# Gated delta-rule attention and block-quantised gated feed-forward layer, post-norm

A Trainium2 kernel in raw Bass, and a series of changes to it. Each change is traced through the code, then its result is given.

The kernel splits the 4096 positions into 32 tiles of 128, and `turns` pipelines them: in one turn, stage A prepares tile t + 1, stage B runs the delta rule on tile t, and stage C does the norms and the feed-forward of tile t - 1. Every engine but SP walks the same `SCHEDULE` list, with a `Fori` loop of 15 double turns between straight-line turns. The eight PSUM banks form three rings, `RA`, `RB` and `RC`, whose `filled` and `emptied` semaphores count fills by TensorE and reads by ScalarE or VectorE. A `Tally` turns a tile number and a count within the tile into a semaphore threshold, `t * per + n`, plus a `base` where setup has already raised that semaphore. A setup block loads, transposes and quantises the weights and clears the state buffers before the pipeline starts.

## The inputs

The reference program's inputs, by name, type and shape:

~~~text
L0_attn_x: float32 [2, 4096, 256]
L0_attn_W_qkvz: float32 [256, 4096]
L0_attn_W_ba: float32 [256, 16]
L0_attn_conv_w: float32 [3072, 1, 4]
L0_attn_dt_bias: float32 [8]
L0_attn_A_log: float32 [8]
L0_attn_norm_weight: float32 [128]
L0_attn_W_out: float32 [1024, 256]
L0_ffn_w_gate: float32 [704, 256]
L0_ffn_w_up: float32 [704, 256]
L0_ffn_w_down: float32 [256, 704]
~~~

## The kernel

This version passes the check below. Parts that the changes do not touch are left out, as marked.

~~~python
from contextlib import ExitStack
import concourse.bass as bass
from concourse import mybir
F32 = mybir.dt.float32
I32 = mybir.dt.int32
ALU = mybir.AluOpType
ACT = mybir.ActivationFunctionType
AX = mybir.AxisListType
P = 128
NB = 2
T = 4096
C = 256
CB = C // P
H = 8
D = 128
HD = 4 * D
TAPS = 4
HALO = TAPS - 1
I = 704
IH = I // 2
IT = (I + P - 1) // P
ILAST = I - (IT - 1) * P
QB = 16
NT = T // P
U = NB * H
G = 4
NG = H // G
S32 = 32
NQ = P // S32
L2_EPS = 1e-6
RMS_EPS = 1e-6
LN_EPS = 1e-5
ROUND = 1.5 * 2.0 ** 22
TIE_DOWN = 1.0 + 2.0 ** -22
RAW = 4
SQ = 4
GATE_STEPS = 19
LEVELS = [2, 4, 8, 16]
CONST = {"ident": (0, P), "upper": (P, P), "strict": (2 * P, P), "first": (3 * P, S32)}
for _n, _s in enumerate(LEVELS):
    CONST[f"level{_s}"] = (3 * P + S32 * (_n + 1), S32)
CONST_COLS = 3 * P + S32 * (len(LEVELS) + 1)
# ... lines 43 to 46 left out
    def put(name, a):
        at, n = CONST[name]
        out[:, at:at + n] = a
# ... lines 50 to 58 left out
A_FIRST = [("xT",)]
# ... lines 60 to 66 left out
A_SMALL = [("ba",), ("gsum",)] + [("decay", g) for g in range(NB * NG)]
A_V = []
# ... lines 69 to 73 left out
A_Z = [("z", b, n) for b in range(NB) for n in range(NG)]
A_ORDER = [x for x in A_FIRST + A_SMALL + A_V + A_Z if x[0] != "act"]
B_HALF = ([("kt", g) for g in range(NG)] + [("vt", g) for g in range(NG)] + [("kq", n) for n in range(H // 2)]
# ... lines 77 to 81 left out
C_ORDER = [("xqT", b) for b in range(NB)] + [x for b in range(NB) for x in
                                             [("gate", b, 0), ("up", b, 0), ("gate", b, 1), ("up", b, 1),
                                              ("hqT", b, 0), ("hqT", b, 1), ("down", b)]]
A_FILL = {x: n for n, x in enumerate(A_ORDER)}
B_FILL = {(b,) + x: b * len(B_HALF) + n for b in range(NB) for n, x in enumerate(B_HALF)}
C_FILL = {x: n for n, x in enumerate(C_ORDER)}
def schedule():
    early = [("A",) + x for x in A_FIRST]
    c = [("C", "ln"), ("C", "x1"), ("C", "quant_x"), ("C", "xqT")]
    for b in range(NB):
        c += [("C", "gu", b), ("C", "quant_h", b), ("C", "hqT", b), ("C", "down", b)]
    c += [("C", "ln2"), ("C", "out")]
    fill0 = early[:1]
    rest = early[1:]
    while rest or c:
        fill0 += c[:1]
        c = c[1:]
        fill0 += rest[:2]
        rest = rest[2:]
    fill1 = [("A",) + x for x in A_SMALL + A_V]
    late = [("A",) + x for x in A_Z]
    out = []
    for b, fillers in ((0, fill0), (1, fill1)):
        todo = list(fillers)
        def put(n):
            out.extend(todo[:n])
            del todo[:n]
        def steps(*names):
            out.extend(("B", x[0], b) + x[1:] for x in names)
        rate = 2 if b == 0 else 1
        steps(("ec",), ("kt", 0))
        if b == 0:
            put(1)
        steps(("kt", 1), ("vt", 0), ("vt", 1))
        if b == 0:
            put(2)
        steps(("kq", 0), ("kq", 1), ("kq", 2), ("kq", 3), ("first",))
        put(2 * rate)
        steps(("P", 2), ("ks", 0))
        put(rate)
        steps(("XX", 2), ("qs", 0))
        put(rate)
        steps(("P", 4), ("ks", 1))
        put(rate)
        steps(("XX", 4), ("qs", 1))
        put(rate)
        for s in (8, 16):
            steps(("P", s))
            put(rate)
            steps(("XX", s))
            put(rate)
        for x in ("P32", "X32", "P64", "X64"):
            steps((x,))
            put(rate)
        steps(("y", 0), ("y", 1))
        put(1)
        steps(("o", 0), ("o", 1), ("ds", 0), ("ds", 1), ("norm",))
        put(len(todo))
        steps(("gated",))
        if b == 1:
            out.extend(late[:2])
        steps(("hT", 0), ("hT", 1))
        if b == 1:
            out.extend(late[2:])
        steps(("proj",))
    return out
SCHEDULE = schedule()
class Tally:
    def __init__(self, sem, per, base=0):
        self.sem, self.per, self.base = sem, per, base
    def wait(self, eng, t, n):
        if isinstance(t, int):
            if t * self.per + n > 0:
                eng.wait_ge(self.sem, t * self.per + n + self.base)
        else:
            eng.wait_ge(self.sem, t * self.per + (n + self.base))
class Ring:
    def __init__(self, tiles, filled, emptied, fills, order, base=0):
        self.tiles, self.order = tiles, order
        n = len(tiles)
        assert fills % n == 0
        self.filled = [Tally(s, fills // n) for s in filled]
        self.emptied = [Tally(s, fills // n, base) for s in emptied]
    def place(self, key):
        i = self.order[key]
        return i % len(self.tiles), i // len(self.tiles)
    def bank(self, key):
        bank, _ = self.place(key)
        return self.tiles[bank], self.filled[bank].sem
    def to_fill(self, pe, t, key):
        bank, k = self.place(key)
        self.emptied[bank].wait(pe, t, k)
        return self.tiles[bank], self.filled[bank].sem
    def to_read(self, eng, t, key):
        bank, k = self.place(key)
        self.filled[bank].wait(eng, t, k + 1)
        return self.tiles[bank], self.emptied[bank].sem
    def read(self, t, key):
        bank, k = self.place(key)
        return self.emptied[bank], t, k + 1
    def room(self, t, key):
        bank, k = self.place(key)
        return self.emptied[bank], t, k
    def wait_read(self, eng, t, key):
        bank, k = self.place(key)
        self.emptied[bank].wait(eng, t, k + 1)
def post_ln_delta_ffn(nc, x, W_qkvz, W_ba, conv_w, dt_bias, A_log, norm_weight, W_out, w_gate, w_up, w_down, consts, out):
    with ExitStack() as ctx:
        def sb(name, shape, dt=F32):
            return ctx.enter_context(nc.sbuf_tensor(name, shape, dt))
        def sem(name):
            return ctx.enter_context(nc.semaphore(name))
# ... lines 194 to 205 left out
        def const(name):
            at, n = CONST[name]
            return cst[:, at:at + n]
# ... lines 209 to 223 left out
        E = sb("E", [P, U, P])
# ... lines 225 to 228 left out
        MA = sb("MA", [P, H, 2, P])
# ... lines 230 to 233 left out
        XX = sb("XX", [P, 2, H, S32])
        W = sb("W", [P, H, S32])
        W64 = sb("W64", [P, H, 2 * S32])
        X64 = sb("X64", [2 * S32, H, 2 * S32])
        XTF = sb("XTF", [P, H, P])
        S = sb("S", [P, U, D])
# ... lines 240 to 242 left out
        x1pre = sb("x1pre", [P, NB, C])
        stats = sb("stats", [P, NB, 6])
        mv = sb("mv", [P, NB, 2])
        var = sb("var", [P, NB])
        rstd = sb("rstd", [P, NB])
        x1 = sb("x1", [P, NB, C])
        amax = sb("amax", [P, 3, I // QB])
        qy = sb("qy", [P, I])
        qm = sb("qm", [P, I])
        xqT = sb("xqT", [P, CB, NB, P])
        sg = sb("sg", [P, 2, IH])
        hh = sb("hh", [P, I])
        hqT = sb("hqT", [P, IT, P])
        banks = [ctx.enter_context(nc.psum_tensor(f"bank{i}", [P, 512], F32)) for i in range(8)]
        filled = [sem(f"filled{i}") for i in range(8)]
        emptied = [sem(f"emptied{i}") for i in range(8)]
        RA = Ring(banks[0:3], filled[0:3], emptied[0:3], len(A_ORDER), A_FILL)
        RB = Ring(banks[3:6], filled[3:6], emptied[3:6], NB * len(B_HALF), B_FILL)
        RC = Ring(banks[6:8], filled[6:8], emptied[6:8], len(C_ORDER), C_FILL, base=1)
        def tally(name, per):
            return Tally(sem(name), per)
        x_loaded = [tally(f"x_loaded{i}", 8) for i in range(2)]
        conv_done = tally("conv_done", 3 * HALO * H)
        silu_done = tally("silu_done", 3 * H)
        sq_done = tally("sq_done", 2 * H)
        gate_step = tally("gate_step", GATE_STEPS)
        gate_exp = tally("gate_exp", 2)
        gm_ready = tally("gm_ready", NB * NG)
        egn_ready = tally("egn_ready", 1)
        E_ready = tally("E_ready", NB * NG)
        rk_ready = tally("rk_ready", 1)
        nk_ready = tally("nk_ready", 1)
        cc_ready = tally("cc_ready", 1)
        Ec_ready = tally("Ec_ready", NB * NG)
        diag_ready = tally("diag_ready", NB)
        first_T = tally("first_T", NB * NQ)
        first_X = tally("first_X", NB)
        msq_ready = tally("msq_ready", U)
        mqe_ready = tally("mqe_ready", NB)
        ff_ready = tally("ff_ready", NB)
        gated = tally("gated", U)
        ln_step = tally("ln_step", 2 * (2 * NB + 1))
        rstd_ready = tally("rstd_ready", 2)
        x1_ready = tally("x1_ready", NB)
        quant = tally("quant", 10 * (1 + NB))
        out_ready = tally("out_ready", NB)
        stored = Tally(sem("stored"), 16, base=1)
        waited = sem("waited")
        def turns(eng, body):
            body(-1, 1, True, False, False)
            body(0, 0, True, True, False)
            with eng.Fori(0, (NT - 2) // 2) as i:
                body(i * 2 + 1, 1, True, True, True)
                body(i * 2 + 2, 0, True, True, True)
            body(NT - 1, (NT - 1) % 2, False, True, True)
            body(NT, NT % 2, False, False, True)
        def bc(ap, shape, axis=2):
            return ap.unsqueeze(axis).broadcast_to(shape)
        def wait_apart(eng, *needs):
            most = {}
            for tally, t, n in needs:
                most[tally] = max(n, most.get(tally, n))
            *others, last = most.items()
            t = needs[0][1]
            for tally, n in others:
                tally.wait(eng, t, n)
            tally, n = last
            assert not isinstance(t, int) or t * tally.per + n > 0
            eng.wait_ge(tally.sem, t * tally.per + (n + tally.base)).then_inc(waited, 1)
        def view(a):
            return a.rearrange("p (b h) -> p b h", b=NB)
        def quantise(dve, step, src, y, m, scale, cols, dst):
            n = cols // QB
            def blocks(a):
                return a.rearrange("p (n q) -> p n q", q=QB)
            def wide(k):
                return bc(scale[:, k, 0:n], [P, n, QB])
            step(dve.tensor_reduce(scale[:, 0, 0:n], blocks(src), AX.X, ALU.max, apply_absolute_value=True))
            step(dve.tensor_scalar(scale[:, 0, 0:n], scale[:, 0, 0:n], 1.0 / 6.0, 1e-12, ALU.mult, ALU.max))
            step(dve.tensor_scalar(scale[:, 1, 0:n], scale[:, 0, 0:n], TIE_DOWN, None, ALU.mult))
            step(dve.reciprocal(scale[:, 2, 0:n], scale[:, 1, 0:n]))
            step(dve.tensor_tensor(blocks(y), blocks(src), wide(2), ALU.mult))
            step(dve.tensor_scalar(m.bitcast(I32), y.bitcast(I32), 0x7F800000, None, ALU.bitwise_and))
            step(dve.tensor_scalar(m, m, 1.0, ROUND, ALU.max, ALU.mult))
            step(dve.tensor_tensor(y, y, m, ALU.add))
            step(dve.tensor_tensor(y, y, m, ALU.subtract))
            step(dve.tensor_tensor(blocks(dst), blocks(y), wide(0), ALU.mult))
# ... lines 330 to 336 left out
        WT = 2 * IT * C
        CH = WT // 2
# ... lines 339 to 344 left out
        with nc.Block() as block:
            @block.sync
            def _(sp):
                sp.wait_ge(w_zeroed, 1)
                for w, src in enumerate((w_gate, w_up)):
                    sp.dma_start(wgt[:, w, 0:IT - 1, :], src[0:(IT - 1) * P, :].rearrange("(i p) c -> p i c", p=P)).then_inc(w_loaded, 16)
                    sp.dma_start(wgt[0:ILAST, w, IT - 1, :], src[(IT - 1) * P:I, :]).then_inc(w_loaded, 16)
                sp.dma_start(wdt, w_down.rearrange("(k p) i -> p k i", p=P)).then_inc(w_loaded, 16)
                sp.dma_start(cst[:, :], consts).then_inc(w_loaded, 16)
                sp.dma_start(wo[:, :, :], W_out.rearrange("(h d) c -> d h c", d=D)).then_inc(w_loaded, 16)
                sp.dma_start(nw[:, :], norm_weight.rearrange("(d o) -> d o", o=1)).then_inc(w_loaded, 16)
                sp.dma_start(dtb[:, :], dt_bias.partition_broadcast(P)).then_inc(w_loaded, 16)
                sp.dma_start(nega[:, :], A_log.partition_broadcast(P)).then_inc(w_loaded, 16)
                sp.dma_start(cw[:, :, :], conv_w.rearrange("(j p) o k -> p j (o k)", p=P)).then_inc(w_loaded, 16)
                sp.dma_start(wba[:, :, :], W_ba.rearrange("(k p) n -> p k n", p=P)).then_inc(w_loaded, 16)
                for k in range(CB):
                    sp.dma_start(wq[:, k, :], W_qkvz[k * P:(k + 1) * P, :]).then_inc(w_loaded, 16)
                sp.dma_start(half_pow[0:1, 0, 0:1], consts[0:1, 0:1]).then_inc(w_loaded, 16)
                sp.wait_ge(w_loaded, 16 * n_loads)
            @block.gpsimd
            def _(pool):
                pool.memset(S[:, :, :], 0.0).then_inc(stored.sem, 1)
                pool.memset(XTF[:, :, :], 0.0).then_inc(RC.emptied[0].sem, 1)
                pool.memset(X64[:, :, :], 0.0).then_inc(RC.emptied[1].sem, 1)
                pool.memset(xT[:, :, :, :, :], 0.0)
                pool.memset(ones[:, :], 1.0)
                pool.wait_ge(w_loaded, 16 * n_loads)
                pool.memset(half_pow[:, 0, :], 0.5)
                pool.memset(half_pow[:, 1, :], -0.5)
            @block.vector
            def _(dve):
                dve.memset(wgt[:, :, IT - 1, :], 0.0).then_inc(w_zeroed, 1)
                count = [0]
                def step(ins):
                    count[0] += 1
                    ins.then_inc(set_step, 1)
                    dve.wait_ge(set_step, count[0])
                dve.wait_ge(w_loaded, 16 * n_loads)
                dve.wait_ge(set_exp, 1)
                step(dve.tensor_scalar(nega[:, :], nega[:, :], -1.0, None, ALU.mult))
                step(dve.tensor_scalar(wo[:, :, :], wo[:, :, :], nw[:, 0:1], None, ALU.mult))
                for c in range(2):
                    cols = wtmp[:, c * CH:(c + 1) * CH]
                    quantise(dve, step, cols, wy, wm[:, 0:CH], wscale, CH, cols)
                cols = wtmp[:, WT:WT + 2 * I]
                quantise(dve, step, cols, wy[:, 0:2 * I], wm[:, 0:2 * I], wscale, 2 * I, cols)
                assert count[0] == 32
                n = 0
                for b in range(7):
                    dve.wait_ge(w_turned, b + 1)
                    if b < 6:
                        w, i0 = b // 3, 2 * (b % 3)
                        for i in range(i0, i0 + 2):
                            rows = P if i < IT - 1 else ILAST
                            dve.tensor_copy(wgu[:, :, w * I + i * P:w * I + i * P + rows],
                                            banks[b][:, (i - i0) * 256:(i - i0 + 1) * 256]
                                            .rearrange("p (k r) -> p k r", k=CB)[:, :, 0:rows])
                dve.tensor_copy(wd[:, 0:2, :], banks[6][:, :].rearrange("p (i c) -> p i c", i=2)).then_inc(w_copied, 1)
                dve.wait_ge(w_turned, 8)
                dve.tensor_copy(wd[:, 2:4, :], banks[7][:, :].rearrange("p (i c) -> p i c", i=2)).then_inc(w_copied, 1)
                dve.wait_ge(w_turned, 9)
                dve.tensor_copy(wd[:, 4, :], banks[6][:, 0:256])
                dve.tensor_copy(wd[0:ILAST, 5, :], banks[6][0:ILAST, 256:512])
            @block.scalar
            def _(act):
                act.wait_ge(w_loaded, 16 * n_loads)
                act.activation(nega[:, :], nega[:, :], ACT.Exp).then_inc(set_exp, 1)
            @block.tensor
            def _(pe):
                pe.wait_ge(set_step, 32)
                for b in range(6):
                    w, i0 = b // 3, 2 * (b % 3)
                    for i in range(i0, i0 + 2):
                        for k in range(CB):
                            at = (i - i0) * 256 + k * P
                            last = pe.transpose(banks[b][:, at:at + P], wgt[:, w, i, k * P:(k + 1) * P], ident)
                    last.then_inc(w_turned, 1)
                for b in range(3):
                    if b == 2:
                        pe.wait_ge(w_copied, 1)
                    for i in range(2 * b, 2 * b + 2):
                        n = P if i < IT - 1 else ILAST
                        for k in range(CB):
                            at = (i - 2 * b) * 256 + k * P
                            last = pe.transpose(banks[6 + b % 2][0:n, at:at + P], wdt[:, k, i * P:i * P + n], ident)
                    last.then_inc(w_turned, 1)
# ... lines 431 to 434 left out
        def _(sp):
            def body(t, par, a, b, c):
                if a:
                    if not (isinstance(t, int) and t < 1):
                        RB.wait_read(sp, t - 1, (NB - 1, "proj"))
                    src = xr[t + 1] if isinstance(t, int) else xr[bass.ds(t + 1, 1)].rearrange("o p b c -> (o p) b c")
                    sp.dma_start(xin[:, 1 - par, :, :], src).then_inc(x_loaded[1 - par].sem, 16)
                if c:
                    out_ready.wait(sp, t - 1, NB)
                    dst = outr[t - 1] if isinstance(t, int) else outr[bass.ds(t - 1, 1)].rearrange("o p b c -> (o p) b c")
                    sp.dma_start(dst, x1[:, :, :]).then_inc(stored.sem, 16)
            turns(sp, body)
            stored.wait(sp, NT - 1, 16)
        @block.tensor
        def _(pe):
            def stage_a(t, par, step):
# ... lines 451 to 458 left out
                elif kind == "conv":
                    RA.wait_read(pe, t, ("xT",))
                    j = step[1]
                    col = (j % H) * HD + (j // H) * D
# ... lines 463 to 471 left out
                elif kind == "ba":
                    RA.wait_read(pe, t, ("xT",))
                    for b in range(NB):
                        for k in range(CB):
# ... lines 476 to 486 left out
                elif kind == "z":
                    _, b, n = step
                    RA.wait_read(pe, t, ("xT",))
                    for k in range(CB):
                        wz = wq[:, k, :].rearrange("p (h d) -> p h d", d=HD)[:, n * G:(n + 1) * G, 3 * D:]
                        last = pe.matmul(ps[:, :], xT[:, par, k, b, HALO:], wz, start=(k == 0), stop=(k == CB - 1))
                last.then_inc(done, 1)
            def stage_b(t, par, step):
# ... lines 495 to 499 left out
                room = RB.room(t, key)
                def after(*fill):
                    if RB.place((b,) + fill)[0] != RB.place(key)[0]:
                        RB.wait_read(pe, t, (b,) + fill)
                if kind == "kt" and rest[0] == 0 and b == 0:
                    silu_done.wait(pe, t, 3 * H)
                elif kind == "P" and rest[0] == LEVELS[0]:
                    wait_apart(pe, room, (diag_ready, t, b + 1), (first_X, t, b + 1))
                elif kind == "P":
                    wait_apart(pe, room, RB.read(t, (b, "XX", rest[0] // 2)))
                elif kind == "XX":
                    wait_apart(pe, room, RB.read(t, (b, "P", rest[0])))
                elif kind == "P32":
                    wait_apart(pe, room, RB.read(t, (b, "XX", LEVELS[-1])))
                elif kind == "X32":
                    wait_apart(pe, room, RB.read(t, (b, "P32")))
                elif kind == "P64":
                    wait_apart(pe, room, RB.read(t, (b, "X32")))
                elif kind == "X64":
                    wait_apart(pe, room, RB.read(t, (b, "P64")))
                elif kind in ("ks", "qs"):
                    if RB.place((b, "ds", rest[0]))[0] != RB.place(key)[0]:
                        RB.wait_read(pe, t - 1, (b, "ds", rest[0]))
                elif kind == "y":
                    after("X64")
# ... lines 525 to 540 left out
                def col(h, width=P):
                    return slice((h - heads[0]) * width, (h - heads[0] + 1) * width)
# ... lines 543 to 604 left out
            def stage_c(t, step):
                kind = step[0]
                if kind == "xqT":
                    quant.wait(pe, t, 10)
                    for b in range(NB):
                        ps, done = RC.to_fill(pe, t, ("xqT", b))
                        for k in range(CB):
                            at = b * C + k * P
                            last = pe.transpose(ps[:, k * P:(k + 1) * P], qy[:, at:at + P], ident)
                        last.then_inc(done, 1)
                elif kind == "gu":
                    b = step[1]
                    RC.wait_read(pe, t, ("xqT", b))
                    for n in range(2):
                        for w, name in enumerate(("gate", "up")):
                            ps, done = RC.to_fill(pe, t, (name, b, n))
                            at = w * I + n * IH
                            for k in range(CB):
                                last = pe.matmul(ps[:, 0:IH], xqT[:, k, b, :], wgu[:, k, at:at + IH],
                                                 start=(k == 0), stop=(k == CB - 1))
                            last.then_inc(done, 1)
                elif kind == "hqT":
                    b = step[1]
                    quant.wait(pe, t, 10 * (b + 2))
                    for n in range(2):
                        ps, done = RC.to_fill(pe, t, ("hqT", b, n))
                        for i in range(3 * n, 3 * n + 3):
                            rows = P if i < IT - 1 else ILAST
                            last = pe.transpose(ps[0:rows, (i - 3 * n) * P:(i - 3 * n + 1) * P], hh[:, i * P:i * P + rows], ident)
                        last.then_inc(done, 1)
                elif kind == "down":
                    b = step[1]
                    ps, done = RC.to_fill(pe, t, ("down", b))
                    RC.wait_read(pe, t, ("hqT", b, 0))
                    RC.wait_read(pe, t, ("hqT", b, 1))
                    for i in range(IT):
                        rows = P if i < IT - 1 else ILAST
                        last = pe.matmul(ps[:, 0:C], hqT[0:rows, i, :], wd[0:rows, i, :], start=(i == 0), stop=(i == IT - 1))
                    last.then_inc(done, 1)
            def body(t, par, a, b, c):
                for step in SCHEDULE:
                    if step[0] == "A" and a and step[1] != "act":
                        stage_a(t + 1, 1 - par, step[1:])
                    elif step[0] == "B" and b:
                        stage_b(t, par, step[1:])
                    elif step[0] == "C" and c:
                        stage_c(t - 1, step[1:])
            turns(pe, body)
        @block.scalar
        def _(act):
            def copy(dst, src, **kw):
                return act.activation(dst, src, ACT.Copy, **kw)
            def stage_a(t, par, step):
# ... lines 658 to 676 left out
                if kind == "decay" and step[1] == 0:
                    for b in range(NB):
                        RB.wait_read(act, t - 1, (b, "kq", H // 2 - 1))
                if kind == "xT":
                    RA.wait_read(act, t - 1, ("xT",))
                    copy(xT[:, par, :, :, 0:HALO], xT[:, 1 - par, :, :, P:])
                ps, free = RA.to_read(act, t, step)
# ... lines 684 to 700 left out
            def stage_b(t, par, step):
                kind, b = step[0], step[1]
                rest = step[2:]
                if kind == "norm":
                    RB.wait_read(act, t, (b, "o", 0))
                    RB.wait_read(act, t, (b, "o", 1))
                    for h in range(H):
                        n = b * H + h
# ... lines 709 to 748 left out
            def stage_c(t, step):
                kind = step[0]
                if kind == "xqT":
                    for b in range(NB):
                        ps, free = RC.to_read(act, t, ("xqT", b))
                        copy(xqT[:, :, b, :], ps[:, 0:C].rearrange("p (k c) -> p k c", k=CB)).then_inc(free, 1)
                elif kind == "gu":
                    b = step[1]
                    for n in range(2):
                        if b:
                            RC.wait_read(act, t, ("up", 0, n))
                        else:
                            RC.wait_read(act, t - 1, ("down", 1))
                        ps, free = RC.to_read(act, t, ("gate", b, n))
                        act.activation(sg[:, n, :], ps[:, 0:IH], ACT.Silu).then_inc(free, 1)
                elif kind == "hqT":
                    b = step[1]
                    ps, free = RC.to_read(act, t, ("hqT", b, 0))
                    copy(hqT[:, 0:3, :], ps[:, 0:3 * P].rearrange("p (i c) -> p i c", i=3)).then_inc(free, 1)
                    ps, free = RC.to_read(act, t, ("hqT", b, 1))
                    copy(hqT[:, 3:5, :], ps[:, 0:2 * P].rearrange("p (i c) -> p i c", i=2))
                    copy(hqT[0:ILAST, 5, :], ps[0:ILAST, 2 * P:3 * P]).then_inc(free, 1)
            def body(t, par, a, b, c):
                for step in SCHEDULE:
                    if step[0] == "A" and a:
                        stage_a(t + 1, 1 - par, step[1:])
                    elif step[0] == "B" and b:
                        stage_b(t, par, step[1:])
                    elif step[0] == "C" and c:
                        stage_c(t - 1, step[1:])
            turns(act, body)
        @block.gpsimd
        def _(pool):
            zero, one = pool.to_reg(0.0), pool.to_reg(1.0)
            def stage_a(t, par, step):
                kind = step[0]
                if kind == "act" and step[1] < H:
                    m = step[1]
                    if m % 2 == 0:
                        key = ("sumsq", (m // 2 - 1) % 4)
                        RA.wait_read(pool, t if m else t - 1, key)
                    for j in (2 * m, 2 * m + 1):
                        silu_done.wait(pool, t, j + 1)
                        pool.tensor_tensor(sq[:, j % SQ, :, :], qk[:, par, j, :, :], qk[:, par, j, :, :],
                                           ALU.mult).then_inc(sq_done.sem, 1)
                elif kind == "gsum":
                    RA.wait_read(pool, t, ("sumsq", 3))
                    pool.tensor_tensor(nk[:, par, :], sk[:, par, :], half_pow[:, 0, :], ALU.pow).then_inc(nk_ready.sem, 1)
                elif kind == "decay":
                    g = step[1]
                    gate_step.wait(pool, t, GATE_STEPS)
                    if g >= 2:
                        RA.wait_read(pool, t, ("decay", g - 2))
                    else:
                        RA.wait_read(pool, t - 1, ("decay", g + 2))
                    pool.tensor_tensor(gm[:, g % 2, :, :], bc(strict, [P, G, P], 1), bc(gate[:, g * G:(g + 1) * G], [P, G, P]),
                                       ALU.mult).then_inc(gm_ready.sem, 1)
                    if g >= 1:
                        mask(t, g - 1)
                    if g == NB * NG - 1:
                        mask(t, g)
            def mask(t, g):
                wait_apart(pool, RA.read(t, ("decay", g)))
                e = E[:, g * G:(g + 1) * G, :]
                pool.affine_select(out=e, in_=e, compare_op=ALU.is_ge, fill=zero, base=0, pattern=[[0, G], [1, P]],
                                   channel_multiplier=-1).then_inc(E_ready.sem, 1)
            def stage_b(t, step):
                kind, b = step[0], step[1]
                if kind == "first":
                    wait_apart(pool, *[RB.read(t, (b, "kq", n)) for n in range(H // 2)])
                    m = MA[:, :, 1, :]
                    pool.affine_select(out=m, in_=m, compare_op=ALU.not_equal, fill=one, base=0, pattern=[[0, H], [1, P]],
                                       channel_multiplier=-1).then_inc(diag_ready.sem, 1)
                elif kind == "norm":
                    mqe_ready.wait(pool, t, b + 1)
                    pool.tensor_tensor(ff[:, :], mqe[:, :], half_pow[:, 1, 0:H], ALU.pow).then_inc(ff_ready.sem, 1)
            def stage_c(t, step):
                if step[0] in ("ln", "ln2"):
                    n = 1 if step[0] == "ln" else 2
                    ln_step.wait(pool, t, n * (2 * NB + 1))
                    pool.tensor_tensor(rstd[:, :], var[:, :], half_pow[:, 1, 0:NB], ALU.pow).then_inc(rstd_ready.sem, 1)
            def body(t, par, a, b, c):
                for step in SCHEDULE:
                    if step[0] == "A" and a:
                        stage_a(t + 1, 1 - par, step[1:])
                    elif step[0] == "B" and b:
                        stage_b(t, step[1:])
                    elif step[0] == "C" and c:
                        stage_c(t - 1, step[1:])
            turns(pool, body)
        @block.vector
        def _(dve):
            def chain(tally, t, first):
                count = [first]
                def step(ins):
                    count[0] += 1
                    ins.then_inc(tally.sem, 1)
                    tally.wait(dve, t, count[0])
                return step, count
            def stage_a(t, par, step):
                kind = step[0]
                if kind == "conv" and step[1] % 2:
                    j = step[1]
                    for i in range(2 * HALO):
                        jj, k = j - 1 + i % 2, i // 2
                        if i < 2:
                            RA.wait_read(dve, t, ("conv", jj))
                        else:
                            conv_done.wait(dve, t, HALO * (j - 1) + i - 1)
# ... lines 858 to 872 left out
                elif kind == "gsum":
                    RA.wait_read(dve, t, ("sumsq", 3))
                    dve.reciprocal(sm[:, 7, :], sk[:, par, :]).then_inc(rk_ready.sem, 1)
                    rk_ready.wait(dve, t, 1)
                    dve.tensor_tensor(cc[:, par, :], sm[:, 7, :], beta[:, :], ALU.mult).then_inc(cc_ready.sem, 1)
                    RA.wait_read(dve, t, ("gsum",))
                    dve.tensor_scalar(eg[:, par, 2, :], eg[:, par, 1, :], -1.0, None, ALU.mult).then_inc(egn_ready.sem, 1)
            def gates(t):
# ... lines 881 to 883 left out
                dve.tensor_copy(ba[:, :, :, :], ps[:, 0:NB * 2 * H].rearrange("p (b h k) -> p b h k", b=NB, k=2)).then_inc(free, 1)
                RA.wait_read(dve, t, ("ba",))
                dve.tensor_tensor(view(y), ba[:, :, :, 1], bc(dtb[:, :], [P, NB, H], 1), ALU.add).then_inc(gate_step.sem, 1)
                gate_step.wait(dve, t, 1)
# ... lines 888 to 902 left out
            def stage_b(t, par, step):
# ... lines 904 to 906 left out
                if kind == "ec":
                    cc_ready.wait(dve, t, 1)
                    E_ready.wait(dve, t, NB * NG)
                    for g in range(NG):
                        us = slice(b * H + g * G, b * H + (g + 1) * G)
                        dve.tensor_tensor(E[:, us, :], E[:, us, :], bc(cc[:, par, us], [P, G, P]), ALU.mult).then_inc(Ec_ready.sem, 1)
                    Ec_ready.wait(dve, t, (b + 1) * NG)
                    return
                if kind == "first":
                    diag_ready.wait(dve, t, b + 1)
                    for n in range(NQ):
                        q = slice(S32 * n, S32 * (n + 1))
                        dve.tensor_tensor(XX[q, 0, :, :], MA[q, :, 1, q], bc(const("first")[q, :], [S32, H, S32], 1),
                                          ALU.mult).then_inc(first_T.sem, 1)
                    first_T.wait(dve, t, (b + 1) * NQ)
                    dve.transpose(XX[:, 1, :, :].rearrange("p h c -> p (h c)"),
                                  XX[:, 0, :, :].rearrange("p h c -> p (h c)")).then_inc(first_X.sem, 1)
                    return
                if kind == "norm":
                    msq_ready.wait(dve, t, (b + 1) * H)
                    dve.scalar_tensor_tensor(out=mqe[:, :], in0=msq[:, :], scalar=1.0 / D, in1=qe[:, par, b * H:(b + 1) * H],
                                             op0=ALU.mult, op1=ALU.add).then_inc(mqe_ready.sem, 1)
                    return
                if kind == "gated":
                    ff_ready.wait(dve, t, b + 1)
                    if b == 0:
                        for z in A_Z[-3:]:
                            RA.wait_read(dve, t, z)
                    for h in range(H):
                        dve.scalar_tensor_tensor(out=oo[:, h, :], in0=oo[:, h, :], scalar=ff[:, h:h + 1], in1=zs[:, b, h, :],
                                                 op0=ALU.mult, op1=ALU.mult).then_inc(gated.sem, 1)
                    return
                if kind not in ("kt", "vt", "kq", "P", "ks", "o", "ds", "proj"):
                    return
                ps, free = RB.to_read(dve, t, (b, kind) + rest)
                four = ps[:, :].rearrange("p (h c) -> p h c", h=G)
                if rest:
                    hs = slice(rest[0] * G, (rest[0] + 1) * G)
                if kind == "kt":
                    ins = dve.tensor_tensor(ks[:, hs, :], four, E[:, u0:u0 + G, P - 1:P].broadcast_to([P, G, P]), ALU.mult)
                elif kind == "vt":
                    nk_ready.wait(dve, t, 1)
                    ins = dve.tensor_tensor(vt[:, hs, :], four, bc(nk[:, par, u0:u0 + G], [P, G, P]), ALU.mult)
                elif kind == "kq":
                    h = 2 * rest[0]
                    ins = dve.tensor_tensor(MA[:, h:h + 2, :, :], ps[:, :].rearrange("p (h k i) -> p h k i", h=2, k=2),
# ... lines 953 to 956 left out
                elif kind == "ks":
                    if rest[0] == 0:
                        egn_ready.wait(dve, t, 1)
                        for g in range(NG):
                            RB.wait_read(dve, t, (b, "vt", g))
                    for n in range(G):
                        v = vt[:, rest[0] * G + n, :]
                        ins = dve.scalar_tensor_tensor(out=v, in0=four[:, n, :], scalar=eg[:, par, 2, u0 + n:u0 + n + 1], in1=v,
                                                       op0=ALU.mult, op1=ALU.add)
                elif kind == "o":
                    RB.wait_read(dve, t, (b, "qs", rest[0]))
                    ins = dve.tensor_tensor(oo[:, hs, :], four, oo[:, hs, :], ALU.add)
                elif kind == "ds":
                    for n in range(G):
                        s = S[:, u0 + n, :]
                        ins = dve.scalar_tensor_tensor(out=s, in0=s, scalar=eg[:, par, 0, u0 + n:u0 + n + 1], in1=four[:, n, :],
                                                       op0=ALU.mult, op1=ALU.add)
                elif kind == "proj":
                    ins = dve.tensor_tensor(x1pre[:, b, :], ps[:, 0:C], xin[:, par, b, :], ALU.add)
                ins.then_inc(free, 1)
            def layer_norm(t, src, n):
                step, count = chain(ln_step, t, n * (2 * NB + 1))
                for b in range(NB):
                    dve.bn_stats(stats[:, b, :], src[:, b, :]).then_inc(ln_step.sem, 1)
                count[0] += 2 * NB
                wait_apart(dve, (ln_step, t, count[0] - NB))
                for b in range(NB):
                    dve.bn_aggr(mv[:, b, :], stats[:, b, :]).then_inc(ln_step.sem, 1)
                ln_step.wait(dve, t, count[0])
                step(dve.tensor_scalar(var[:, :], mv[:, :, 1], LN_EPS, None, ALU.add))
            def stage_c(t, step):
                kind = step[0]
                if kind == "ln":
                    for b in range(NB):
                        RB.wait_read(dve, t, (b, "proj"))
                    layer_norm(t, x1pre, 0)
                elif kind == "x1":
                    rstd_ready.wait(dve, t, 1)
                    stored.wait(dve, t, 0)
                    for b in range(NB):
                        dve.tensor_scalar(x1[:, b, :], x1pre[:, b, :], mv[:, b, 0:1], rstd[:, b:b + 1],
                                          ALU.subtract, ALU.mult).then_inc(x1_ready.sem, 1)
                elif kind == "quant_x":
                    x1_ready.wait(dve, t, NB)
                    n = NB * C
                    quantise(dve, chain(quant, t, 0)[0], x1[:, :, :].rearrange("p b c -> p (b c)"), qy[:, 0:n], qm[:, 0:n],
                             amax, n, qy[:, 0:n])
                elif kind == "gu":
                    b = step[1]
                    if b == 1:
                        RC.wait_read(dve, t, ("hqT", 0, 1))
                    for n in range(2):
                        RC.wait_read(dve, t, ("gate", b, n))
                        ps, free = RC.to_read(dve, t, ("up", b, n))
                        dve.tensor_tensor(hh[:, n * IH:(n + 1) * IH], sg[:, n, :], ps[:, 0:IH], ALU.mult).then_inc(free, 1)
                elif kind == "quant_h":
                    b = step[1]
                    for n in range(2):
                        RC.wait_read(dve, t, ("up", b, n))
                    quantise(dve, chain(quant, t, 10 * (b + 1))[0], hh[:, :], qy[:, :], qm[:, :], amax, I, hh[:, :])
                elif kind == "down":
                    b = step[1]
                    ps, free = RC.to_read(dve, t, ("down", b))
                    dve.tensor_tensor(x1[:, b, :], ps[:, 0:C], x1[:, b, :], ALU.add).then_inc(free, 1)
                elif kind == "ln2":
                    for b in range(NB):
                        RC.wait_read(dve, t, ("down", b))
                    layer_norm(t, x1, 1)
                elif kind == "out":
                    rstd_ready.wait(dve, t, 2)
                    for b in range(NB):
                        dve.tensor_scalar(x1[:, b, :], x1[:, b, :], mv[:, b, 0:1], rstd[:, b:b + 1],
                                          ALU.subtract, ALU.mult).then_inc(out_ready.sem, 1)
            def body(t, par, a, b, c):
                for step in SCHEDULE:
                    if step[0] == "A" and a:
                        stage_a(t + 1, 1 - par, step[1:])
                    elif step[0] == "B" and b:
                        stage_b(t, par, step[1:])
                    elif step[0] == "C" and c:
                        stage_c(t - 1, step[1:])
            turns(dve, body)
_INS = ["L0_attn_x", "L0_attn_W_qkvz", "L0_attn_W_ba", "L0_attn_conv_w", "L0_attn_dt_bias", "L0_attn_A_log",
        "L0_attn_norm_weight", "L0_attn_W_out", "L0_ffn_w_gate", "L0_ffn_w_up", "L0_ffn_w_down"]
def kernel(**inputs):
# ... lines 1042 to 1048 left out
    for name, a in given:
        arrays[f"in_{name}_dram"] = a
        args.append(nc.dram_tensor(f"in_{name}_dram", a.shape, _mybir.dt.from_np(a.dtype), kind="ExternalInput").ap())
    args.append(nc.dram_tensor("out_0_dram", (NB, T, C), _mybir.dt.float32, kind="ExternalOutput").ap())
# ... lines 1053 to 1056 left out
~~~

## The check

Each version is built for the chip and then run in the instruction-level simulator with its race detector on. The run must end, and the outputs must be finite and agree with the reference within bounds. A version can fail by a data race (a PSUM bank conflict among them), a semaphore race, a deadlock, NaN or inf, wrong values, a read of memory that it has not written, or a refusal by the build. The simulator fills memory that was never written with NaN and refuses most reads of bytes that still belong to an earlier tile.

## Change 1, to the kernel above

~~~diff
--- before.py
+++ after.py
@@ -286,7 +286,7 @@
         x1_ready = tally("x1_ready", NB)
         quant = tally("quant", 10 * (1 + NB))
         out_ready = tally("out_ready", NB)
-        stored = Tally(sem("stored"), 16, base=1)
+        stored = tally("stored", 16)
         waited = sem("waited")
         def turns(eng, body):
             body(-1, 1, True, False, False)
~~~

The `stored` tally is now made without `base=1`, so its waits ask for one less, while the setup memset of `S` still adds 1 to `stored.sem`. Two things are to be checked: whether `stored.wait(dve, t, 0)` passes only after every earlier store has finished reading `x1`, and whether `stored.wait(sp, NT - 1, 16)` passes only after the last store has landed in full.

`stored.sem` has two sources. Setup's `pool.memset(S[:, :, :], 0.0).then_inc(stored.sem, 1)` adds 1, and each `sp.dma_start(dst, x1[:, :, :]).then_inc(stored.sem, 16)` adds 16. When the stores of tiles 0 to t - 1 are complete the count is 16t + 1, while `stored.wait(dve, t, 0)` now asks for 16t. In `body(NT - 1, ...)` stage C handles tile 30 and asks for 480. The memset and 29 stores give 465, so 15 of the 16 increments of tile 29's store meet the wait.

The Trainium skill's page on DMA says that up to 16 engines finish independently and that only the full 16 shows all data moved. DVE can therefore start rewriting `x1` while one engine still reads it for tile 29. The wait names a value inside a DMA's increment.

`stored.wait(sp, NT - 1, 16)` asks for 31 * 16 + 16 = 512, and the complete count is 513. It has the same fault, but SP comes to it only after all turns, behind DVE's wait for tile 30.

Verdict: it fails with a semaphore race.

Result: the version failed with a semaphore race.

~~~text
SemaphoreRace: DVE (I-10631) waits for semaphore $142 stored >= 480, which can be met part-way through SP (I-290) (incremented it to 481): on hardware the wait may pass before all of it has landed.
~~~

## Change 2, to the kernel above

This one passes the check and is taken as given; a later change starts from it.

~~~diff
--- before.py
+++ after.py
@@ -308,7 +308,7 @@
                 tally.wait(eng, t, n)
             tally, n = last
             assert not isinstance(t, int) or t * tally.per + n > 0
-            eng.wait_ge(tally.sem, t * tally.per + (n + tally.base)).then_inc(waited, 1)
+            eng.wait_ge(tally.sem, t * tally.per + n).then_inc(waited, 1)
         def view(a):
             return a.rearrange("p (b h) -> p b h", b=NB)
         def quantise(dve, step, src, y, m, scale, cols, dst):
~~~

## Change 3, on top of change 2

~~~diff
--- before.py
+++ after.py
@@ -152,16 +152,16 @@
     def wait(self, eng, t, n):
         if isinstance(t, int):
             if t * self.per + n > 0:
-                eng.wait_ge(self.sem, t * self.per + n + self.base)
+                eng.wait_ge(self.sem, t * self.per + n)
         else:
-            eng.wait_ge(self.sem, t * self.per + (n + self.base))
+            eng.wait_ge(self.sem, t * self.per + n)
 class Ring:
-    def __init__(self, tiles, filled, emptied, fills, order, base=0):
+    def __init__(self, tiles, filled, emptied, fills, order):
         self.tiles, self.order = tiles, order
         n = len(tiles)
         assert fills % n == 0
         self.filled = [Tally(s, fills // n) for s in filled]
-        self.emptied = [Tally(s, fills // n, base) for s in emptied]
+        self.emptied = [Tally(s, fills // n) for s in emptied]
     def place(self, key):
         i = self.order[key]
         return i % len(self.tiles), i // len(self.tiles)
@@ -258,7 +258,7 @@
         emptied = [sem(f"emptied{i}") for i in range(8)]
         RA = Ring(banks[0:3], filled[0:3], emptied[0:3], len(A_ORDER), A_FILL)
         RB = Ring(banks[3:6], filled[3:6], emptied[3:6], NB * len(B_HALF), B_FILL)
-        RC = Ring(banks[6:8], filled[6:8], emptied[6:8], len(C_ORDER), C_FILL, base=1)
+        RC = Ring(banks[6:8], filled[6:8], emptied[6:8], len(C_ORDER), C_FILL)
         def tally(name, per):
             return Tally(sem(name), per)
         x_loaded = [tally(f"x_loaded{i}", 8) for i in range(2)]
@@ -286,7 +286,7 @@
         x1_ready = tally("x1_ready", NB)
         quant = tally("quant", 10 * (1 + NB))
         out_ready = tally("out_ready", NB)
-        stored = Tally(sem("stored"), 16, base=1)
+        stored = tally("stored", 16)
         waited = sem("waited")
         def turns(eng, body):
             body(-1, 1, True, False, False)
@@ -363,9 +363,9 @@
                 sp.wait_ge(w_loaded, 16 * n_loads)
             @block.gpsimd
             def _(pool):
-                pool.memset(S[:, :, :], 0.0).then_inc(stored.sem, 1)
-                pool.memset(XTF[:, :, :], 0.0).then_inc(RC.emptied[0].sem, 1)
-                pool.memset(X64[:, :, :], 0.0).then_inc(RC.emptied[1].sem, 1)
+                pool.memset(S[:, :, :], 0.0)
+                pool.memset(XTF[:, :, :], 0.0)
+                pool.memset(X64[:, :, :], 0.0)
                 pool.memset(xT[:, :, :, :, :], 0.0)
                 pool.memset(ones[:, :], 1.0)
                 pool.wait_ge(w_loaded, 16 * n_loads)
~~~

The base offset leaves all wait thresholds, `RC` and `stored` lose `base=1`, and the memsets of `S`, `XTF` and `X64` no longer increment semaphores. Two things are to be checked: whether those three memsets are ordered before the first uses of their buffers by something else, and whether every threshold on `stored` and `RC.emptied` matches the increments that remain.

`body(0, 0, True, True, False)` runs stage B of tile 0 with `c` false. The printed waits on `RC.emptied` are in `stage_c`, and those on `stored` are in DVE's `stage_c` and after SP's turns. No `stage_c` touches `S`, `XTF` or `X64`; `S` is first updated in stage B by `ds`. The removed increments therefore never stood between a memset and a first use. The setup `nc.Block()` does: `pool.memset(xT[:, :, :, :, :], 0.0)` carries no increment in the passing kernel, and ACT's first `xT` step reads that buffer after a `wait_read` that emits nothing, since its threshold is not positive. The three memsets come earlier on the same queue, which the Trainium skill's TensorE page calls strict FIFO per Q7 core.

`stored.sem` now rises only by 16 per store. DVE's 16t means that stores 0 to t - 1 are complete, and SP's 512 means all 32. `RC` has 16 fills over two banks, so `per` is 8, and each fill's reader adds one to `free`. A fill waits for 8t + k and a read for 8t + k + 1, both now counted from 0.

Verdict: it passes the check.

Result: the version passed the check.

## Change 4, to the kernel above

~~~diff
--- before.py
+++ after.py
@@ -161,7 +161,7 @@
         n = len(tiles)
         assert fills % n == 0
         self.filled = [Tally(s, fills // n) for s in filled]
-        self.emptied = [Tally(s, fills // n, base) for s in emptied]
+        self.emptied = [Tally(s, fills // n) for s in emptied]
     def place(self, key):
         i = self.order[key]
         return i % len(self.tiles), i // len(self.tiles)
~~~

`Ring` now builds its `emptied` tallies without `base`, while `RC` still passes `base=1` and two setup memsets still increment `RC.emptied`. Two things are to be checked: whether `RC.to_fill` lets a bank be overwritten only after its previous reader has finished, and whether `RC.wait_read` passes only after the reader that it names has finished with `xqT`, `sg`, `hqT` or `x1`.

`C_ORDER` holds 16 fills over two banks, so each `RC.emptied` tally has `per` 8. The memsets of `XTF` and `X64` still leave both semaphores at 1 before any fill is read. On the first of the two banks, `("xqT", 0)` has k = 0 and `("gate", 0, 0)` has k = 1. For the first tile in stage C, `RC.to_fill` for that gate asks for 0 * 8 + 1 = 1, which the memset alone supplies. The bank is given back while ACT may still be copying out of it.

`RC.wait_read(pe, t, ("xqT", b))` with b = 0 stands just before and asks for 1 on the same semaphore. ACT's `copy(xqT[:, :, b, :], ...)` raises it from 1 to 2 when it finishes, so the wait can pass before the copy finishes. The first gate matmul then reads `xqT[:, k, b, :]` with no order after the write of those columns, which is a data race.

The waits that guard `sg`, `hqT` and `x1` are short by the same 1. `xqT` is the first buffer that stage C hands from one engine to another through this ring, so its race comes first.

Verdict: it fails with a data race.

Result: the version failed with a data race.

~~~text
RaceCondition: Single-core race (core 0)
READ(xqT) without proper synchronization with prior op WRITE(xqT) which is Activation instruction #265, but this READ is only synchronized with Activation instructions through #262.
Prior Instruction I-6835 : ACT Activation wait:S[filled6]>=R[Activation_tmp_6832] out=[dt.float32@xqT_set:[[512, 128], [256, 2], [1, 128]]] in=[dt.float32@bank6_set:[[512, 128], [1, 256]], 0, 1, 0] func=ActivationFunctionType.Copy  update:S[emptied6]++1
Current Instruction I-2181 :  PE Matmult wait:S[emptied6]>=R[PE_tmp_2177] out=[dt.float32@bank6_set:[[512, 128], [1, 352]]] in=[dt.float32@wgu_set:[[2816, 128], [1, 352]], dt.float32@xqT_set:[[512, 128], [1, 128]]] start_tensor_calc=True stop_tensor_calc=False tile_size=(128, 128) tile_position=(0, 0) 
~~~

## Change 5, on top of change 3

~~~diff
--- before.py
+++ after.py
@@ -147,8 +147,8 @@
     return out
 SCHEDULE = schedule()
 class Tally:
-    def __init__(self, sem, per, base=0):
-        self.sem, self.per, self.base = sem, per, base
+    def __init__(self, sem, per):
+        self.sem, self.per = sem, per
     def wait(self, eng, t, n):
         if isinstance(t, int):
             if t * self.per + n > 0:
@@ -930,8 +930,9 @@
                 if kind == "gated":
                     ff_ready.wait(dve, t, b + 1)
                     if b == 0:
-                        for z in A_Z[-3:]:
-                            RA.wait_read(dve, t, z)
+                        for bb in range(NB):
+                            for n in range(NG):
+                                RA.wait_read(dve, t, ("z", bb, n))
                     for h in range(H):
                         dve.scalar_tensor_tensor(out=oo[:, h, :], in0=oo[:, h, :], scalar=ff[:, h:h + 1], in1=zs[:, b, h, :],
                                                  op0=ALU.mult, op1=ALU.mult).then_inc(gated.sem, 1)
@@ -978,11 +979,10 @@
                 step, count = chain(ln_step, t, n * (2 * NB + 1))
                 for b in range(NB):
                     dve.bn_stats(stats[:, b, :], src[:, b, :]).then_inc(ln_step.sem, 1)
-                count[0] += 2 * NB
-                wait_apart(dve, (ln_step, t, count[0] - NB))
+                count[0] += NB
+                ln_step.wait(dve, t, count[0])
                 for b in range(NB):
-                    dve.bn_aggr(mv[:, b, :], stats[:, b, :]).then_inc(ln_step.sem, 1)
-                ln_step.wait(dve, t, count[0])
+                    step(dve.bn_aggr(mv[:, b, :], stats[:, b, :]))
                 step(dve.tensor_scalar(var[:, :], mv[:, :, 1], LN_EPS, None, ALU.add))
             def stage_c(t, step):
                 kind = step[0]
~~~

`Tally` drops `base`, `gated` waits on every `z` fill rather than the last three, and `layer_norm` waits on `ln_step` directly and after each `bn_aggr`. Two things are to be checked: whether each `bn_aggr` reads `stats` only after its `bn_stats` has finished, with `ln_step` counts still matching, and whether the `z` waits cover all of `zs` and can always be met.

`layer_norm` starts its count at 0 or 5. The two `bn_stats` add 2 to `ln_step`, `count[0] += NB` gives 2 or 7, and `ln_step.wait(dve, t, count[0])` holds DVE until both have finished writing `stats`. Each `bn_aggr` then goes through `step`, which adds 1 and waits for it, giving 3 and 4, or 8 and 9. The `tensor_scalar` on `var` makes 5 or 10. That is ten per tile, equal to `2 * (2 * NB + 1)`, and Pool's `n * (2 * NB + 1)` asks for 5 and 10. `mv` is complete before `var` is computed.

`A_Z` has four keys, (0,0), (0,1), (1,0) and (1,1), the last four of `A_ORDER`, and each fill carries `G` = 4 heads of 128 columns, 16 heads in all. `RA` has three banks, so (0,0) and (1,1) share one, and the wait for (0,0) asks one less than the wait for (1,1) on that semaphore. The added wait is thus met whenever the wait for (1,1) is. Those fills belong to stage A of this tile, which the `SCHEDULE` pass of the turn before issues, so `gated` waits for nothing behind itself.

Verdict: it passes the check.

Result: the version passed the check.
